# A change to a kernel

A Trainium2 kernel in raw Bass. Each change is traced through the code before it is run; then its result is given, and at the end why.

## The inputs

The reference program's inputs, by name, type and shape:

~~~text
x: float32 [64, 128, 256]
adj: float32 [64, 128, 128]
L0_gnn_Wq: float32 [256, 256]
L0_gnn_bq: float32 [256]
L0_gnn_Wk: float32 [256, 256]
L0_gnn_bk: float32 [256]
L0_gnn_Wv: float32 [256, 256]
L0_gnn_bv: float32 [256]
L0_gnn_Wo: float32 [256, 256]
L0_gnn_bo: float32 [256]
L0_gnn_g1: float32 [256]
L0_gnn_b1: float32 [256]
L0_gnn_g2: float32 [256]
L0_gnn_b2: float32 [256]
L0_gnn_Wf1: float32 [256, 1024]
L0_gnn_bf1: float32 [1024]
L0_gnn_Wf2: float32 [1024, 256]
L0_gnn_bf2: float32 [256]
L1_gnn_W1: float32 [256, 256]
L1_gnn_a_src1: float32 [8, 32]
L1_gnn_a_dst1: float32 [8, 32]
L1_gnn_g1: float32 [256]
L1_gnn_b1: float32 [256]
L1_gnn_W2: float32 [256, 256]
L1_gnn_a_src2: float32 [1, 256]
L1_gnn_a_dst2: float32 [1, 256]
L1_gnn_g2: float32 [256]
L1_gnn_b2: float32 [256]
~~~

## The kernel

This version passes the check below. Parts that the changes do not touch are left out, as marked.

~~~python
from contextlib import ExitStack
import concourse.bass as bass
from concourse import mybir
F32 = mybir.dt.float32
F32R = mybir.dt.float32r
ALU = mybir.AluOpType
ACT = mybir.ActivationFunctionType
AX = mybir.AxisListType.X
P = 128
D = 256
KT = D // P
G = 4
W4 = G * P
H = 8
HD = D // H
HA = HD + 1
FF = 4 * D
FT = FF // P
LOGIT_SCALE = HD ** -0.5
# ... lines 20 to 28 left out
def wait_for(eng, sem, value):
    if isinstance(value, int) and value <= 0:
        return
    eng.wait_ge(sem, value)
def build(nc, x, adj, wq, bq, wk, bk, wv, bv, wo, bo, g1, b1, g2, b2, wf1, bf1, wf2, bf2,
          w1, as1, ad1, lg1, lb1, w2, as2, ad2, lg2, lb2, out):
    NG = x.shape[0]
    NC = NG // G
    assert x.shape[1:] == (P, D) and NC >= 4 and NC % 2 == 0
    ctx = ExitStack()
    with ctx:
        def sb(name, shape, dt=F32):
            return ctx.enter_context(nc.sbuf_tensor(name, shape, dt))
        def sem(name):
            return ctx.enter_context(nc.semaphore(name))
        def psum(name):
            return ctx.enter_context(nc.psum_tensor(name, [P, 512], F32))
# ... lines 46 to 48 left out
        ident = sb("ident", [P, P])
# ... lines 50 to 54 left out
        for name, kt, n in (("wq", KT, D), ("wk", KT, D), ("wv", KT, D), ("wf1", KT, FF),
                            ("wf2", FT, D), ("w1", KT, D), ("w2", KT, D), ("wst1", KT, P), ("wst2", KT, P)):
# ... lines 57 to 73 left out
        half_row = sb("half_row", [P, 2])
# ... lines 75 to 80 left out
        xn = sb("xn", [P, G, D])
        xh = sb("xh", [P, KT, W4], F32R)
        xl = sb("xl", [P, KT, W4], F32R)
        REGION = 58 * 1024
        base_of_region = (nc.sbuf_base + 31) // 32 * 32
        sb("region", [P, REGION // 4 + 8])
        def overlay(base, limit):
            at = [base]
            def alloc(name, shape, dt=F32):
                t = nc.alloc_sbuf_tensor_at(name, shape, dt, offset=at[0])
                n = 4
                for d in shape[1:]:
                    n *= d
                at[0] += (n + 31) // 32 * 32
                assert at[0] <= limit, name
                return t
            return alloc
        o = overlay(base_of_x + NG * D * 2, base_of_x + NG * D * 4)
# ... lines 99 to 102 left out
        o = overlay(base_of_x + 3 * G * D * 4, base_of_x + NG * D * 2)
        scaled = {"wf1": o("wf1_g", [P, KT, FF]), "w1": o("w1_g", [P, KT, D]), "w2": o("w2_g", [P, KT, D])}
        prod = o("prod", [P, KT, D])
        wa = o("wa", [P, 2, 2, KT, H])
        wag = o("wag", [P, 2, 2, KT, H])
# ... lines 108 to 112 left out
        o = overlay(base_of_region, base_of_region + REGION)
        q_sb = [o(f"q{r}", [P, 2, W4]) for r in range(2)]
        k_sb = [o(f"k{r}", [P, 2, W4]) for r in range(2)]
        v_sb = [o(f"v{r}", [P, G * H * HA]) for r in range(2)]
        ft_sb = [o(f"ft{r}", [P, G, P]) for r in range(2)]
        e_sb = o("e_sb", [P, 2 * H, P])
        pt_sb = [o(f"pt_sb{r}", [P, 2 * H, P]) for r in range(2)]
        att = o("att", [P, D])
        att_t = o("att_t", [P, D])
        nmx = o("nmx", [P, 2 * H])
        rsum = o("rsum", [P, H])
        rinv = o("rinv", [P, H])
        b_wide = [o(f"b_wide{n}", [P, KT, P]) for n in range(3)]
        o = overlay(base_of_region, base_of_region + REGION)
        gh = o("gh", [P, FT, W4], F32R)
# ... lines 128 to 144 stand in the diff
        row_e = o("row_e", [P, W4])
        row_c = [o(f"row_c{r}", [P, W4]) for r in range(2)]
        inv = [o(f"inv{r}", [P, W4]) for r in range(2)]
        atc = o("atc", [P, G, D])
        crec = o("crec", [P, G, H])
        xhd = [xh, o("xh2", [P, KT, W4], F32R)]
        xld = [xl, o("xl2", [P, KT, W4], F32R)]
        CA, CB, CC, CD = 0, NC, 2 * NC, 3 * NC
        F = [psum("F0"), psum("F1")]
        BK = ctx.enter_context(nc.psum_tensor("BK", [P, 6, 512], F32))
        LE = BK[:, 0:4, :].rearrange("p r (q n) -> p r q n", n=P)
        O_ps = BK[:, 4, 0:H * HA].rearrange("p (h c) -> p h c", c=HA)
        D_O = (3, 4, 3, 4)
        ROW = {CC: F[1], CD: BK[:, 5, :]}
        def head_out(bank, h):
            return BK[:, bank, h * HA:h * HA + AVW]
        def head_in(t, g, h):
            return t[:, (g * H + h) * HA:(g * H + h) * HA + AVW]
        AT_ps = BK[:, 4, 0:D]
        WO_ps = BK[:, 5, 0:D]
# ... lines 165 to 173 left out
        ln_st, ln_mv, ln_ve, ln_rs, ln_xn, ln_t, ln_xh, ln_xl = (
            sem(n) for n in ("ln_st", "ln_mv", "ln_ve", "ln_rs", "ln_xn", "ln_t", "ln_xh", "ln_xl"))
# ... lines 176 to 187 left out
        c_gt, c_st_done, c_rows, c_rb, c_bqt, c_bq, c_h, c_hb, c_one, c_zero = (
            sem(n) for n in ("c_gt", "c_st_done", "c_rows", "c_rb", "c_bqt", "c_bq", "c_h", "c_hb", "c_one", "c_zero"))
        c_rp, c_lo, c_tms, c_ex = sem("c_rp"), sem("c_lo"), sem("c_tms"), sem("c_ex")
        c_pp, c_o, c_ev, c_rec, c_att, c_x = (sem(n) for n in ("c_pp", "c_o", "c_ev", "c_rec", "c_att", "c_x"))
        r_mn, r_far, r_sh, r_e, r_c, r_t, r_q = (sem(n) for n in ("r_mn", "r_far", "r_sh", "r_e", "r_c", "r_t", "r_q"))
        r_inv = [sem("r_inv0"), sem("r_inv1")]
# ... lines 194 to 196 left out
        EPS = {CA: eps_l0, CB: eps_l0, CC: eps_l1, CD: eps_l1}
        def nm_count(c, first):
            return c if first == CA else c - (CC - NC)
# ... lines 200 to 211 left out
        def hb_view(par, layer):
            if layer == 0:
                return hb[par][:, 0:G * H * HA].rearrange("p (g h c) -> p g h c", g=G, h=H)
# ... lines 215 to 223 left out
        def _(dve):
            def stats(c, i, g):
                dve.bn_stats(st[:, g, :], xs(i, g)).then_inc(ln_st, 1)
            def aggr(c):
                for g in range(G):
                    dve.bn_aggr(mv[:, g, :], st[:, g, :]).then_inc(ln_mv, 1)
            def normalise(c, i, graphs=range(G)):
                dve.wait_ge(ln_rs, c + 1)
                wait_for(dve, ln_t, c * KT)
                for g in graphs:
                    dve.tensor_scalar(xn[:, g, :], xs(i, g), mv[:, g, 0:1], rstd[:, g:g + 1],
                                      ALU.subtract, ALU.mult).then_inc(ln_xn, 1)
            def ln_lo(c):
                for kt in range(KT):
                    dve.wait_ge(ln_xh, c * KT + kt + 1)
                    dve.tensor_tensor(xl[:, kt, :], F[kt][:], xh[:, kt, :].bitcast(F32), ALU.subtract).then_inc(ln_xl, 1)
# ... lines 240 to 245 left out
            def split(name, gain_at):
                hi, lo, w = whl[name][0], whl[name][1], stage[name]
                kts = w.shape[1]
                for kt in range(kts):
                    if gain_at is None:
                        done(dve.tensor_copy(hi[:, kt, :], w[:, kt, :]))
                    else:
                        done(dve.tensor_scalar(hi[:, kt, :], w[:, kt, :], cols[:, gain_at + kt:gain_at + kt + 1], None, ALU.mult))
                settle()
                for kt in range(kts):
                    if gain_at is None:
                        done(dve.tensor_tensor(lo[:, kt, :], w[:, kt, :], hi[:, kt, :].bitcast(F32), ALU.subtract))
                    else:
                        done(dve.scalar_tensor_tensor(out=lo[:, kt, :], in0=w[:, kt, :], scalar=cols[:, gain_at + kt:gain_at + kt + 1],
                                                      in1=hi[:, kt, :].bitcast(F32), op0=ALU.mult, op1=ALU.subtract))
# ... lines 261 to 269 left out
            aggr(0)
# ... lines 271 to 351 left out
            def setup_biases():
                dve.wait_ge(setup_pe, 2)
                done(dve.tensor_tensor(bo_bc[:], BK[:, 3, 0:D], bo_bc[:], ALU.add))
                done(dve.tensor_tensor(bcol[:, 6:14], BK[:, 4, 6:14], cols[:, 14:22], ALU.add))
                done(dve.tensor_scalar(cb[0][:], marks[:, 6:7], FACTOR_SHIFT, None, ALU.mult))
                settle()
                done(dve.scalar_tensor_tensor(out=cb[0][:], in0=BK[:, 4, 14:15], scalar=-0.8, in1=cb[0][:], op0=ALU.mult, op1=ALU.add))
                done(dve.tensor_tensor(cb[1][:], BK[0:ROWS, 4, 15:16], scl[:], ALU.mult))
                done(dve.tensor_copy(c1_bc[:], BK[:, 5, 0:D]))
                done(dve.tensor_copy(c2_bc[:], BK[:, 5, D:2 * D]))
                setup_at["all"] = steps[0]
            def a_ft_out(i, par):
                dve.wait_ge(a_et, i + 1)
                f = ft_sb[par][:].rearrange("p g n -> p (g n)")
                dve.scalar_tensor_tensor(out=f, in0=F[0][:], scalar=1.0 / 3.0, in1=f, op0=ALU.add, op1=ALU.mult).then_inc(a_ft, 1)
            def a_max(sp, half):
                if half == 0:
                    dve.wait_ge(a_l, sp + 1)
                dve.tensor_reduce(nmx[:, half * H:(half + 1) * H].rearrange("p (r q) -> p r q", r=2), LE[:, 2 * half:2 * half + 2],
                                  AX, ALU.max, negate=True).then_inc(a_nm, 1)
            def a_pt_out(sp, par, pp, r):
                dve.wait_ge(a_tt, sp * 4 + (r + 1))
                f = ft_sb[par][:, 2 * pp:2 * pp + 2, :].unsqueeze(2).to_broadcast([P, 2, KT, P])
                dve.tensor_tensor(pt_sb[pp][:, 4 * r:4 * r + 4, :].rearrange("p (g t) n -> p g t n", t=KT),
                                  LE[:, r].rearrange("p (g t) n -> p g t n", t=KT), f, ALU.mult).then_inc(a_pt, 1)
            def a_norm(s):
# ... lines 378 to 383 left out
                dve.tensor_tensor(att[:].rearrange("p (h d) -> p h d", d=HD), O_ps[:, :, 0:HD],
                                  rinv[:].unsqueeze(2).to_broadcast([P, H, HD]), ALU.mult).then_inc(a_att, 1)
# ... lines 386 to 389 left out
            def a_stats(i, half, par, graphs):
                final = isinstance(i, int) and i == NC - 1
# ... lines 392 to 400 left out
            def a_step(i, half, par):
                first, tail = (isinstance(i, int) and i == n for n in (0, NC))
                for pp in range(2):
                    s, sp = i * G + (2 * pp - G), i * 2 + (pp - 2)
                    back = not (isinstance(s, int) and s < 2)
                    old = not (isinstance(s, int) and s < 3)
# ... lines 407 to 436 left out
                    if pp == 0 and not tail:
                        aggr(i + CA + 1)
# ... lines 439 to 447 left out
            def b_step(i, half, par):
                final = isinstance(i, int) and i == NC - 1
                nxt = 0 if final else i + 1
                for f in range(FT):
# ... lines 452 to 454 left out
                    dve.tensor_tensor(gl[:, f, :], gf[f % 2][:], gh[:, f, :].bitcast(F32), ALU.subtract).then_inc(b_gl, 1)
# ... lines 456 to 460 left out
                    if f == 2:
                        aggr(i + CB + 1)
# ... lines 463 to 465 left out
                for g in range(G):
                    dve.wait_ge(b_o, i * G + g + 1)
                    dve.wait_ge(b_xb, i * G + g + 1)
                    dve.tensor_tensor(xs(i, g), BK[:, 4 + g % 2, 0:D], xs(i, g), ALU.add).then_inc(b_x, 1)
            chunks(dve, b_step)
            def rows_max(i):
                dve.wait_ge(c_st_done, i + NC + 1)
                dve.tensor_reduce(tmx[:], ROW[CD][TROW:TROW + 24, :].rearrange("p (g n) -> p g n", n=P), AX, ALU.max).then_inc(c_rows, 1)
            def rows_cap(i):
                dve.wait_ge(c_ex, i + 1)
                dve.tensor_scalar(rb[0:ROWS, :], rb[0:ROWS, :], ROW_LIMIT, None, ALU.min).then_inc(c_rb, 1)
            def row_minima(i):
                dve.wait_ge(c_st_done, i + 1)
                dve.tensor_reduce(row_mn[:], ROW[CC][:].rearrange("p (g n) -> p g n", n=P), AX, ALU.min).then_inc(r_mn, 1)
            def row_shifts(i):
                dve.wait_ge(r_far, i + 1)
                dve.wait_ge(r_mn, i + 1)
                dve.scalar_tensor_tensor(out=row_sh[:], in0=row_mn[:], scalar=own_row[:, 0:1], in1=far_mx[:],
                                         op0=ALU.mult, op1=ALU.add).then_inc(r_sh, 1)
            def row_limits(i, par):
# ... lines 486 to 499 stand in the diff
                                  ALU.mult).then_inc(c_hb, 1)
            def far_stats(i):
                c = i + CC + 2
                wraps = isinstance(i, int) and i >= NC - 2
                nxt = i + 2 - NC if wraps else i + 2
                dve.wait_ge(ln_mv, c * G)
                if wraps:
                    dve.wait_ge(c_x, C_START + (nxt + 1) * G)
                for g in range(G):
                    stats(c, nxt, g)
# ... lines 510 to 521 stand in the diff
                wait_for(dve, c_att, i * G + C_START)
# ... lines 523 to 571 stand in the diff
                wait_for(dve, d_o, i * G)
                for g in range(G):
                    if g == G - 1:
                        wait_for(dve, ln_st, stats_done)
                    dve.scalar_tensor_tensor(out=pp[0][:, g, :], in0=BK[:, 0, g * P:(g + 1) * P],
                                             scalar=bq_sb[par][:, g, 16:17], in1=gts(i, g),
                                             op0=ALU.max, op1=ALU.mult).then_inc(d_pp, 1)
            def d_recip(i, g):
                dve.wait_ge(d_o, i * G + g + 1)
                dve.reciprocal(crec[:, g, 0:1], BK[:, D_O[g], D:D + 1]).then_inc(d_rec, 1)
            def d_norm(i, half, par, g):
# ... lines 583 to 586 left out
                dve.scalar_tensor_tensor(out=y_sb[par][:, g, :], in0=BK[:, D_O[g], 0:D], scalar=crec[:, g, 0:1],
                                         in1=xs(i, g), op0=ALU.mult, op1=ALU.add).then_inc(d_y, 1)
            def d_lo(i, par):
                for kt in range(KT):
                    dve.wait_ge(ln_xh, (i + CD) * KT + kt + 1)
                    dve.tensor_tensor(xld[par][:, kt, :], F[kt][:], xhd[par][:, kt, :].bitcast(F32), ALU.subtract).then_inc(ln_xl, 1)
            def c2_step(i, half, par):
                back = not (isinstance(i, int) and i == 0)
                more, ahead, far = (not (isinstance(i, int) and i >= NC - n) for n in (1, 2, 3))
                prev = (i - 1, half - (1 - par), 1 - par)
                if ahead:
                    dve.wait_ge(ln_nm, nm_count(i + CD + 1, CD))
                if back:
                    d_scale(i - 1, 1 - par, (i + CD + 3) * G if ahead else 0)
                elif ahead:
                    dve.wait_ge(ln_st, (i + CD + 3) * G)
                if ahead:
                    aggr(i + CD + 2)
# ... lines 605 to 607 left out
                if far:
                    dve.wait_ge(ln_mv, (i + CD + 3) * G)
                    stats(i + CD + 3, i + 3, 0)
# ... lines 611 to 613 left out
                if far:
                    stats(i + CD + 3, i + 3, 1)
# ... lines 616 to 620 left out
                if far:
                    stats(i + CD + 3, i + 3, 2)
                if back:
                    d_norm(*prev, 2)
                if more:
                    d_lo(i + 1, 1 - par)
                if back:
                    d_recip(i - 1, 3)
                if far:
# ... lines 630 to 635 stand in the diff
                stats(CD + 2, 2, g)
            chunks(dve, c2_step, tail=4)
            d_scale(NC - 1, 1)
            for g in range(G):
                d_recip(NC - 1, g)
                d_norm(NC - 1, NC // 2 - 1, 1, g)
        @block.sync
        def _(sp):
            def gate(sem, value):
                if isinstance(value, int) and value <= 0:
# ... lines 646 to 654 left out
            def load_a(i, half, par):
# ... lines 656 to 660 left out
                if isinstance(i, int) and i == 0:
# ... lines 662 to 666 left out
            def a_step(i, half, par):
                if not (isinstance(i, int) and i == NC - 1):
                    load_a(i + 1, half + par, 1 - par)
                if isinstance(i, int) and i == 1:
# ... lines 671 to 682 left out
            def c1_step(i, half, par):
                if not (isinstance(i, int) and i == NC - 1):
                    load_c(i + 1, 1 - par, CC)
            def c2_step(i, half, par):
                if not (isinstance(i, int) and i == 0):
                    gate(d_y, i * G)
                    sp.dma_start(out[bass.ds(i * G - G, G)].rearrange("g p d -> p g d"), y_sb[1 - par][:]).then_inc(y_out[1 - par], 16)
            load_c(0, 0, CC)
# ... lines 691 to 697 left out
        def _(pool):
            pool.sem_inc(c_att, C_START)
            pool.sem_inc(c_x, C_START)
            pool.memset(ident[:], 0.0).then_inc(s_ident, 1)
# ... lines 702 to 706 left out
            pool.affine_select(out=ident[:], in_=ident[:], compare_op=ALU.not_equal, fill=1.0, base=0,
# ... lines 708 to 714 left out
            def setup_gains():
                pool.wait_ge(w_in[2], 32)
                pool.wait_ge(w_in[1], 32)
                for name, gain_at in FF_L1:
                    if gain_at is not None:
                        w = stage[name]
                        pool.tensor_tensor(scaled[name][:], w[:],
                                           cols[:, gain_at:gain_at + KT].unsqueeze(2).to_broadcast([P, KT, w.shape[2]]),
                                           ALU.mult).then_inc(setup_pool, 1)
            def setup_lo():
                pool.wait_ge(setup_pool, 3)
                for n, (name, gain_at) in enumerate(FF_L1):
                    hi, lo = whl[name]
                    pool.wait_ge(setup_act, n + 1)
                    pool.tensor_tensor(lo[:], (stage if gain_at is None else scaled)[name][:],
                                       hi[:].bitcast(F32), ALU.subtract).then_inc(setup_pool, 1)
# ... lines 731 to 735 left out
            def neg_mean_of(c, first):
                pool.wait_ge(ln_rs, c + 1)
                pool.tensor_tensor(ve[:], mv[:, :, 0], rstd[:], ALU.mult).then_inc(ln_mr, 1)
                pool.wait_ge(ln_mr, nm_count(c, first))
                pool.tensor_tensor(neg_mr[:], zero_g[:], ve[:], ALU.subtract).then_inc(ln_nm, 1)
# ... lines 741 to 744 left out
            for first, last in ((CA, NC - 1), (CB, NC - 1), (CC, NC - 1), (CD, NC - 1)):
                def norms(i, half, par, first=first):
                    final = isinstance(i, int) and i == NC - 1
                    if first == CC:
                        add_bias(i, CC, c1_bc, c_xb)
                        if not (isinstance(i, int) and i < 2):
# ... lines 751 to 753 left out
                    if first == CA and not (isinstance(i, int) and i == 0):
                        add_bias(i, CA, bo_bc, a_xb)
                    if first == CD:
                        add_bias(i, CD, c2_bc, d_xb)
                        if not (isinstance(i, int) and i >= NC - 2):
                            pool.wait_ge(ln_xn, (i + CD + 2) * G)
                            rstd_of(i + CD + 2, EPS[CD])
                            neg_mean_of(i + CD + 2, CD)
                    elif first == CC:
                        pool.wait_ge(ln_xn, (i + CC + 2) * G)
                        rstd_of(i + CC + 2, EPS[CC])
                        neg_mean_of(i + CC + 2, CC)
# ... lines 766 to 780 left out
                def rows_lo(e, par):
                    pool.wait_ge(c_rp, e + 1)
                    pool.tensor_tensor(rp[par][32:40, :], rb[32:40, :], rp[par][32:40, :].bitcast(F32), ALU.subtract).then_inc(c_lo, 1)
                    pool.wait_ge(c_lo, e + 1)
                def residual_share(i, par):
                    for g in range(G):
                        pool.wait_ge(c_rec, i + 1)
                        wait_for(pool, c_x, i * G + C_START)
                        pool.tensor_tensor(atc[:, g, :].rearrange("p (h d) -> p h d", d=HD),
                                           o_sb[par][:, g, :].rearrange("p (h c) -> p h c", c=HA)[:, :, 0:HD],
                                           crec[:, g, :].unsqueeze(2).to_broadcast([P, H, HD]), ALU.mult).then_inc(c_att, 1)
# ... lines 792 to 796 left out
                if first == CC:
                    pool.wait_ge(ln_xn, (CC + 1) * G)
                    rstd_of(CC + 1, EPS[CC])
                    neg_mean_of(CC + 1, CC)
                chunks(pool, norms)
                if first == CC:
# ... lines 803 to 807 left out
        def _(act):
            for vec, at in small_cols:
                n = vec.shape[0] // P
                with nc.allow_non_contiguous_dma("a vector as columns"):
                    act.dma_start(cols[:, at:at + n], vec.rearrange("(k p) -> p k", p=P)).then_inc(w_in[3], 16)
# ... lines 813 to 816 left out
            def setup_hi():
                act.wait_ge(setup_pool, 3)
                act.wait_ge(w_in[1], 32)
                for name, gain_at in FF_L1:
                    act.activation(whl[name][0][:], (stage if gain_at is None else scaled)[name][:], ACT.Copy).then_inc(setup_act, 1)
            def ln_hi(c):
                for kt in range(KT):
                    act.wait_ge(ln_t, c * KT + kt + 1)
                    act.activation(xh[:, kt, :], F[kt][:], ACT.Copy).then_inc(ln_xh, 1)
            def a_adj(i, par):
                act.wait_ge(adj_t, i + 1)
                act.activation(ft_sb[par][:].rearrange("p g n -> p (g n)"), F[0][:], ACT.Exp,
                               bias=exp_bias[:, 0:1], scale=2.0).then_inc(a_et, 1)
            def a_qk_out(i, par, n):
                dst = (q_sb, k_sb)[n // 2][par][:, n % 2, :]
                act.wait_ge(a_qk, i * 4 + n + 1)
                act.activation(dst, F[(n + 1) % 2][:], ACT.Identity, bias=bcol[:, n:n + 1],
                               scale=LOGIT_SCALE if n < 2 else 1.0).then_inc(a_qkev, 1)
            def a_v_out(i, par, n):
                act.wait_ge(a_v, i * 2 + n + 1)
                for e in range(2):
                    r = act.activation(v_sb[par][:, (2 * n + e) * H * HA:(2 * n + e + 1) * H * HA].rearrange("p (h c) -> p h c", c=HA)[:, :, 0:HD],
                                       F[1 - n][:, e * D:(e + 1) * D].rearrange("p (h c) -> p h c", c=HD), ACT.Copy)
                r.then_inc(a_vev, 1)
            def a_exps(sp, r):
                if r % 2 == 0:
                    act.wait_ge(a_nm, sp * 2 + (r // 2 + 1))
                for q in range(4):
                    j = 4 * r + q
                    e = act.activation(e_sb[:, j, :], LE[:, r, q, :], ACT.Exp, bias=nmx[:, j:j + 1], scale=1.0)
                e.then_inc(a_e, 1)
            def a_att_copy(s):
                act.wait_ge(a_at, s + 1)
                wait_for(act, a_wo, s)
                act.activation(att_t[:], AT_ps, ACT.Copy).then_inc(a_ac, 1)
            def normalise(i, first, graphs):
                if isinstance(i, int) and i == NC - 1:
                    if first == CD:
# ... lines 855 to 861 left out
                for g in graphs:
                    act.activation(xn[:, g, :], xs(nxt, g), ACT.Identity, scale=rstd[:, g:g + 1],
                                   bias=neg_mr[:, g:g + 1]).then_inc(ln_xn, 1)
            def a_step(i, half, par):
                first, tail = (isinstance(i, int) and i == n for n in (0, NC))
                for pp in range(2):
                    s, sp = i * G + (2 * pp - G), i * 2 + (pp - 2)
                    back = not (isinstance(s, int) and s < 2)
# ... lines 870 to 913 left out
            def b_step(i, half, par):
                for f in range(FT):
# ... lines 916 to 919 left out
                    act.activation(gf[f % 2][:], BK[:, f % 4, :], ACT.Gelu, bias=bcol[:, 6 + f:7 + f])
                    act.activation(gh[:, f, :], BK[:, f % 4, :], ACT.Gelu, bias=bcol[:, 6 + f:7 + f]).then_inc(b_gh, 1)
                ln_hi(i + CB + 1)
            act.activation(warm[:], zero_g[:], ACT.Gelu)
            act.wait_ge(a_x, NG)
            chunks(act, b_step)
# ... lines 926 to 949 stand in the diff
                for to, of in ((0, 64), (64, 0)):
                    r = act.activation(far_mx[to:to + 64, :], row_mn[of:of + 64, :], ACT.Identity, bias=cb[0][of:of + 64, 0:1],
                                       scale=far_row[of:of + 64, 0:1])
                r.then_inc(r_far, 1)
            def row_exps(i):
                act.wait_ge(r_sh, i + 1)
                wait_for(act, r_c, i)
                for g in range(G):
# ... lines 958 to 969 stand in the diff
                normalise(i, CD, range(G))
                rows_shift(i)
                wait_for(act, c_lo, i)
                rows_exp(i)
                if not (isinstance(i, int) and i == NC - 1):
                    d_hi(i + 1, 1 - par)
                wait_for(act, d_bc, i - 1)
                act.wait_ge(c_rb, i + 1)
                act.activation(rp[par][0:ROWS, :], rb[0:ROWS, :], ACT.Copy).then_inc(c_rp, 1)
                bq_out(i, par, 1)
            def d_hi(i, par):
                for kt in range(KT):
                    act.wait_ge(ln_t, (i + CD) * KT + kt + 1)
                    act.activation(xhd[par][:, kt, :], F[kt][:], ACT.Copy).then_inc(ln_xh, 1)
            def rows_shift(i):
                act.wait_ge(c_rows, i + 1)
                act.activation(tms[0:24, :], tmx[:], ACT.Identity, bias=cb[1][0:24, 0:1], scale=msc[0:24, 0:1])
                act.activation(tms[32:40, :], tmx[0:8, :], ACT.Identity, bias=cb[1][0:8, 0:1],
                               scale=msc[0:8, 0:1]).then_inc(c_tms, 1)
            def rows_exp(i):
                act.wait_ge(c_tms, i + 1)
                for g in range(G):
                    r = act.activation(rb[0:ROWS, g * P:(g + 1) * P], ROW[CD][0:ROWS, g * P:(g + 1) * P], ACT.Exp, bias=tms[:, g:g + 1], scale=1.0)
                r.then_inc(c_ex, 1)
            def bq_out(i, par, layer):
                heads = (H, 1)[layer]
# ... lines 996 to 1001 stand in the diff
                act.activation(hb_view(par, layer)[:, :, :, D // heads], row[:, :, 8:8 + heads], ACT.Copy).then_inc(c_one, 1)
            def d_hb(i, par, n):
                e = i + NC
                act.wait_ge(c_bq, e + 1)
                act.wait_ge(c_h, e * 2 + 1 + n)
                for g in range(2 * n, 2 * n + 2):
                    r = act.activation(hb[par][:, g * (D + 1):g * (D + 1) + D],
# ... lines 1009 to 1015 stand in the diff
                    wait_for(act, c_att, (i - 1) * G + C_START)
                act.wait_ge(c_o, i * H + first + heads)
                act.activation(o_sb[par][:, :, first * HA:(first + heads) * HA],
# ... lines 1019 to 1027 stand in the diff
            chunks(act, c2_step)
            d_hb(NC - 1, 1, 1)
        @block.tensor
        def _(pe):
            def three(dst, w_hi, w_lo, m_hi, m_lo, start, stop):
                pe.matmul(dst, w_hi, m_hi, start=start, stop=False)
                pe.matmul(dst, w_hi, m_lo, start=False, stop=False)
                return pe.matmul(dst, w_lo, m_hi, start=False, stop=stop)
            def wide(dst, name, at):
                hi, lo = whl[name]
                for kt in range(KT):
                    r = three(dst, hi[:, kt, at:at + P], lo[:, kt, at:at + P], xh[:, kt, :], xl[:, kt, :], kt == 0, kt == KT - 1)
                return r
            def tall(dst, name, g, start, par=0):
                hi, lo = whl[name]
                for kt in range(KT):
                    n = slice(g * P, (g + 1) * P)
                    pe.matmul(dst, xhd[par][:, kt, n], hi[:, kt, :], start=start and kt == 0, stop=False, skip_group_check=True)
# ... lines 1046 to 1056 stand in the diff
                    r = pe.matmul(BK[0:rows, 4, col:col + 1], w[:, kt, m:m + width], cols[:, b_at + kt:b_at + kt + 1],
                                  start=(kt == 0), stop=(kt == KT - 1), skip_group_check=True)
                return r
            pe.wait_ge(w_in[3], 16 * len(small_cols))
            pe.wait_ge(w_in[0], 64)
            for n, name in enumerate(("wq", "wk", "wv")):
# ... lines 1063 to 1065 left out
            def setup_biases():
# ... lines 1067 to 1070 left out
                pe.wait_ge(setup_dve, setup_at["rows"])
                for layer, b_at in ((0, 22), (1, 26)):
                    bias_column(wc[:, layer], 0, P, b_at, P, 14 + layer)
                for n, (dst, name) in enumerate(((BK[:, 3, 0:D], "wo"), (BK[:, 5, 0:D], "w1"), (BK[:, 5, D:2 * D], "w2"))):
# ... lines 1075 to 1079 left out
            def a_proj(i, n):
                wait_for(pe, *(((ln_xl, (i + CA) * KT + 2)), (a_ft, i + 1), (a_qkev, i * 4 + 1), (a_qkev, i * 4 + 2))[n])
                wide(F[(n + 1) % 2][:], ("wq", "wk")[n // 2], (n % 2) * P).then_inc(a_qk, 1)
            def a_vproj(i, g):
                n, e = g // 2, g % 2
                pe.wait_ge(a_qkev, i * 4 + 3 + n)
                r = tall(F[1 - n][:, e * D:(e + 1) * D], "wv", g, e == 0)
                if e == 1:
                    r.then_inc(a_v, 1)
            def adj_turn(c, half, par, first):
                before = {CA: 0, CC: NC // 2}[first]
                pe.wait_ge(adj_ld[par], (half + 1 + before) * 16)
                pe.wait_ge(ln_xl, c * KT + 1)
                for g in range(G):
                    r = pe.transpose(F[0][:, g * P:(g + 1) * P], adj_in[par][:, g, :], ident[:])
                r.then_inc(adj_t, 1)
            def a_logits(sp, i, par, pp):
                pe.wait_ge(a_qkev, i * 4 + 4)
                wait_for(pe, a_pt, sp * 4)
                for g in range(2):
                    n = slice((2 * pp + g) * P, (2 * pp + g + 1) * P)
                    for t in range(KT):
                        for r in range(4):
                            rows = slice(r * HD, (r + 1) * HD)
                            m = pe.matmul(LE[:, r, 2 * g + t, :], q_sb[par][rows, t, n], k_sb[par][rows, t, n],
                                          start=True, stop=True, tile_position=(r * HD, 0))
                m.then_inc(a_l, 1)
            def a_turn(sp, r):
                pe.wait_ge(a_e, sp * 4 + (r + 1))
                for q in range(4):
                    m = pe.transpose(LE[:, r, q, :], e_sb[:, 4 * r + q, :], ident[:])
                m.then_inc(a_tt, 1)
            def a_av(s, sp, i, par, pp, g):
# ... lines 1113 to 1115 left out
                for h in range(H):
                    j, at = 4 * (h % 4) + 2 * g + h // 4, ((2 * pp + g) * H + h) * HA
                    for c in range(4):
                        rows = slice(c * HD, (c + 1) * HD)
                        m = pe.matmul(O_ps[rows, h, :], pt_sb[pp][:, j, rows], v_sb[par][:, at:at + HA],
                                      start=True, stop=True, tile_position=(0, c * HD))
                m.then_inc(a_o, 1)
            def a_attn_turn(s):
                pe.wait_ge(a_att, s + 1)
                for kt in range(KT):
                    m = pe.transpose(AT_ps[:, kt * P:(kt + 1) * P], att[:, kt * P:(kt + 1) * P], ident[:])
# ... lines 1127 to 1133 left out
            def a_step(i, half, par):
                first, tail = (isinstance(i, int) and i == n for n in (0, NC))
                for pp in range(2):
                    s, sp = i * G + (2 * pp - G), i * 2 + (pp - 2)
                    back = not (isinstance(s, int) and s < 2)
                    old = not (isinstance(s, int) and s < 3)
                    before = (i - 2, par, 1) if pp == 0 else (i - 1, 1 - par, 0)
                    if isinstance(i, int) and i == 1 and pp == 0:
# ... lines 1142 to 1144 left out
                    if pp == 0:
                        wait_for(pe, a_vev, i * 2)
                        ln_turn(i + CA)
# ... lines 1148 to 1199 left out
            def b_step(i, half, par):
                pe.wait_ge(ln_xl, (i + CB) * KT + 2)
                for f in range(FT):
                    wait_for(pe, b_gh, i * FT + (f - 3))
                    wide(BK[:, f % 4, :], "wf1", f * P).then_inc(b_h, 1)
                ln_turn(i + CB + 1)
                hi, lo = whl["wf2"]
                for g in range(G):
                    dst = BK[:, 4 + g % 2, 0:D]
# ... lines 1209 to 1212 left out
                        pe.matmul(dst, gh[:, f, n], hi[:, f, :], start=(f == 0), stop=False)
                        pe.matmul(dst, gl[:, f, n], hi[:, f, :], start=False, stop=False)
                        r = pe.matmul(dst, gh[:, f, n], lo[:, f, :], start=False, stop=(f == FT - 1))
                    r.then_inc(b_o, 1)
            pe.wait_ge(a_x, NG)
            pe.wait_ge(setup_act, setup_act_steps)
# ... lines 1219 to 1226 stand in the diff
            def c_st(i, first, kt, par=0):
                pe.wait_ge(ln_xl, (i + first) * KT + 2)
                hi, lo = whl[("wst1", "wst2")[(first - CC) // NC]]
                r = three(ROW[first][:], hi[:, kt, :], lo[:, kt, :], xhd[par][:, kt, :], xld[par][:, kt, :], kt == 0, kt == KT - 1)
                if kt == KT - 1:
                    r.then_inc(c_st_done, 1)
            def row_turn(i, par):
                pe.wait_ge(r_c, i + 1)
                for g in range(G):
                    r = pe.transpose(ROW[CC][:, g * P:(g + 1) * P], row_c[par][:, g * P:(g + 1) * P], ident[:])
                r.then_inc(r_t, 1)
            def c_b_turn(i):
                pe.wait_ge(c_rb, i + 1)
                for g in range(G):
                    r = pe.transpose(ROW[CD][:, g * P:(g + 1) * P], rb[:, g * P:(g + 1) * P], ident[:])
                r.then_inc(c_bqt, 1)
            def ratios(i, par, t):
                pe.wait_ge(r_inv[t], i + 1)
                wait_for(pe, c_pp, i * H + 4 * t)
                for g in range(G):
                    n = slice(g * P, (g + 1) * P)
                    for r in range(4):
                        rows = slice(r * 32, r * 32 + 4)
                        m = pe.matmul(BK[:, r, n], inv[t][rows, n], row_c[par][rows, n], start=True, stop=True, tile_position=(r * 32, 0))
                m.then_inc(r_q, 1)
            def c_av(i, par, h):
                k = h // 3
                first, heads = HEAD_GROUPS[k]
                pe.wait_ge(c_pp, i * H + h + 1)
                if h == 0:
                    pe.wait_ge(c_hb, i * 2 + 2)
                    pe.wait_ge(c_one, i + 1)
                if h == first:
                    wait_for(pe, c_ev, i * len(HEAD_GROUPS) + (k - 1))
                for g in range(G):
# ... lines 1262 to 1268 stand in the diff
            def c_h_out(g, par):
                r = tall(F[g // 2][:, (g % 2) * D:(g % 2 + 1) * D], "w1", g, g % 2 == 0, par)
                if g % 2 == 1:
# ... lines 1272 to 1309 stand in the diff
                wait_for(pe, d_pp, i * G)
                pe.matmul(BK[:, 0, :], sel[:], rp[par][:], start=True, stop=True).then_inc(d_bc, 1)
            def d_av(i, par, g):
                if g == 0:
                    pe.wait_ge(c_hb, (i + NC) * 2 + 2)
                    pe.wait_ge(c_one, i + NC + 1)
                pe.wait_ge(d_pp, i * G + g + 1)
                wait_for(pe, d_y, i * G + (g - 1))
                pe.matmul(BK[:, D_O[g], 0:D + 1], pp[0][:, g, :], hb[par][:, g * (D + 1):(g + 1) * (D + 1)],
                          start=True, stop=True).then_inc(d_o, 1)
            def d_h(i, par, g):
                r = tall(BK[:, 1 + g // 2, (g % 2) * D:(g % 2 + 1) * D], "w2", g, g % 2 == 0, par)
                if g % 2 == 1:
                    r.then_inc(c_h, 1)
            def c2_step(i, half, par):
                back = not (isinstance(i, int) and i == 0)
# ... lines 1326 to 1328 left out
                for kt in range(KT):
                    c_st(i, CD, kt, par)
                wait_for(pe, c_hb, (i + NC) * 2)
# ... lines 1332 to 1336 left out
                if not (isinstance(i, int) and i == NC - 1):
# ... lines 1338 to 1346 left out
            d_bcast(NC - 1, last)
            for g in range(G):
                d_av(NC - 1, last, g)
# ... lines 1350 to 1368 left out
~~~

## The check

Each version is built for the chip and then run in the instruction-level simulator with its race detector on. The run must end, and the outputs must be finite and agree with the reference within bounds. A version can fail by a data race, a semaphore race, a deadlock, NaN or inf, wrong values, a read of memory that it has not written, or a refusal by the build. The simulator fills memory that was never written with NaN and refuses most reads of bytes that still belong to an earlier tile.

## Change 1, to the kernel above

~~~diff
--- before.py
+++ after.py
@@ -128,17 +128,19 @@
         gl = o("gl", [P, FT, W4], F32R)
         gf = [o(f"gf{r}", [P, W4]) for r in range(2)]
         gt_all = overlay(at_wf1, at_wf1 + 4 * KT * FF * 4)("gt_all", [P, NG * P])
-        o = overlay(base_of_region, base_of_region + 2 * 4 * G * H * HA)
+        base_of_pp = base_of_region + 2 * 4 * G * H * HA
+        o = overlay(base_of_region, base_of_pp)
         y_sb = [o(f"y{r}", [P, G, D]) for r in range(2)]
+        o = overlay(base_of_pp + 5 * 4 * W4, base_of_pp + H * 4 * W4)
+        rb = o("rb", [P, W4])
+        rp = [o(f"rp{r}", [P, W4], F32R) for r in range(2)]
         o = overlay(base_of_region, base_of_region + REGION)
         o_sb = [o(f"o_sb{r}", [P, G, H * HA]) for r in range(2)]
+        pp = [o(f"pp{r}", [P, G, P]) for r in range(H)]
         hb = [o(f"hb{r}", [P, G * H * HA + AVW - HA]) for r in range(2)]
         bq_sb = [o(f"bqs{r}", [P, G, 24]) for r in range(2)]
-        rp = [o(f"rp{r}", [P, W4], F32R) for r in range(2)]
         tmx = o("tmx", [24, G])
         tms = o("tms", [ROWS, G])
-        rb = o("rb", [P, W4])
-        pp = [o(f"pp{r}", [P, G, P]) for r in range(4)]
         far_mx = o("far_mx", [P, G])
         row_mn = o("row_mn", [P, G])
         row_sh = o("row_sh", [P, G])
@@ -486,14 +488,9 @@
                 dve.wait_ge(r_e, i + 1)
                 wait_for(dve, r_q, i * 2 - 2)
                 dve.tensor_scalar(row_c[par][:], row_e[:], row_cap[:, 0:1], None, ALU.min).then_inc(r_c, 1)
-            def inverse_rows(i, par):
-                dve.wait_ge(r_c, i + 1)
-                wait_for(dve, r_q, i * 2 - 1)
-                for to, of in ((0, 64), (64, 0)):
-                    r = dve.tensor_scalar(inv[0][to:to + 64, :], row_c[par][of:of + 64, :], half_row[of:of + 64, 0:1], None, ALU.mult)
-                r.then_inc(r_inv[0], 1)
             def hb_out(e, par, n):
                 dve.wait_ge(c_h, e * 2 + n + 1)
+                wait_for(dve, c_o, (e - 1) * H)
                 dve.tensor_tensor(hb_view(par, 0)[:, 2 * n:2 * n + 2, :, 0:HD],
                                   F[n][:].rearrange("p (g h d) -> p g h d", g=2, h=H),
                                   bq_sb[par][:, 2 * n:2 * n + 2, 8:8 + H].unsqueeze(3).to_broadcast([P, 2, H, HD]),
@@ -510,12 +507,12 @@
             def lo_part(i, par):
                 for kt in range(KT):
                     dve.wait_ge(ln_xh, (i + CC) * KT + kt + 1)
-                    dve.tensor_tensor(xld[par][:, kt, :], F[kt][:], xhd[par][:, kt, :].bitcast(F32), ALU.subtract).then_inc(ln_xl, 1)
+                    dve.tensor_tensor(xld[par][:, kt, :], BK[:, kt, :], xhd[par][:, kt, :].bitcast(F32), ALU.subtract).then_inc(ln_xl, 1)
             def c_scale(i, h):
                 dve.wait_ge(r_q, i * 2 + h // 4 + 1)
                 dve.wait_ge(c_gt, i + 1)
-                wait_for(dve, c_o, i * H + (h - 3))
-                dve.scalar_tensor_tensor(out=pp[h % 4][:].rearrange("p g n -> p (g n)"), in0=BK[:, h % 4, :], scalar=1.0,
+                wait_for(dve, c_o, (i - 1) * H + (h + 1))
+                dve.scalar_tensor_tensor(out=pp[h][:].rearrange("p g n -> p (g n)"), in0=BK[:, h % 4, :], scalar=1.0,
                                          in1=gt_all[:, bass.ds(i * W4, W4)], op0=ALU.max, op1=ALU.mult).then_inc(c_pp, 1)
             def c_recip(i, par):
                 dve.wait_ge(c_ev, i * len(HEAD_GROUPS) + len(HEAD_GROUPS))
@@ -523,49 +520,49 @@
                 dve.reciprocal(crec[:], o_sb[par][:].rearrange("p g (h c) -> p g h c", c=HA)[:, :, :, HD]).then_inc(c_rec, 1)
             def c1_step(i, half, par):
                 back = not (isinstance(i, int) and i == 0)
+                if back:
+                    dve.wait_ge(c_bq, i)
+                    hb_out(i - 1, 1 - par, 1)
+                    c_scale(i - 1, 0)
+                    c_scale(i - 1, 1)
                 row_minima(i)
                 if back:
-                    c_scale(i - 1, 0)
+                    c_scale(i - 1, 2)
+                    c_scale(i - 1, 3)
                 row_shifts(i)
                 if back and not (isinstance(i, int) and i == 1):
                     c_recip(i - 2, par)
-                if back:
-                    for h in range(1, 4):
-                        c_scale(i - 1, h)
-                row_limits(i, par)
-                inverse_rows(i, par)
                 far_stats(i)
                 dve.wait_ge(ln_st, (i + CC + 3) * G)
                 dve.wait_ge(ln_nm, nm_count(i + CC + 1, CC))
+                if back:
+                    c_scale(i - 1, 4)
+                aggr(i + CC + 2)
+                row_limits(i, par)
+                if back:
+                    for h in range(5, H):
+                        c_scale(i - 1, h)
+                lo_part(i + 1, 1 - par)
                 dve.wait_ge(c_bq, i + 1)
                 hb_out(i, par, 0)
-                if back:
-                    c_scale(i - 1, 4)
-                    c_scale(i - 1, 5)
-                hb_out(i, par, 1)
-                aggr(i + CC + 2)
-                if back:
-                    c_scale(i - 1, 6)
-                    c_scale(i - 1, 7)
-                lo_part(i + 1, 1 - par)
             dve.wait_ge(b_x, NG)
             dve.memset(tms[:], 0.0).then_inc(c_zero, 1)
-            dve.memset(rb[:], 0.0).then_inc(c_zero, 1)
             for r in range(2):
                 dve.memset(hb[r][:, G * H * HA:], 0.0).then_inc(c_zero, 1)
-                dve.memset(rp[r][:].bitcast(F32), 0.0).then_inc(c_zero, 1)
-            dve.wait_ge(c_zero, 6)
             dve.wait_ge(ln_mv, (CC + 1) * G)
             for g in range(G):
                 stats(CC + 1, 1, g)
             dve.wait_ge(ln_st, (CC + 2) * G)
             aggr(CC + 1)
             chunks(dve, c1_step)
-            for h in range(H):
+            last = (NC - 1) % 2
+            hb_out(NC - 1, last, 1)
+            for h in range(4):
                 c_scale(NC - 1, h)
-                if h == 0:
-                    c_recip(NC - 2, NC % 2)
-            c_recip(NC - 1, (NC - 1) % 2)
+            c_recip(NC - 2, 1 - last)
+            for h in range(4, H):
+                c_scale(NC - 1, h)
+            c_recip(NC - 1, last)
             def d_scale(i, par, stats_done=0):
                 dve.wait_ge(c_bq, i + NC + 1)
                 dve.wait_ge(d_bc, i + 1)
@@ -630,6 +627,9 @@
                     stats(i + CD + 3, i + 3, 3)
                 if back:
                     d_norm(*prev, 3)
+            dve.wait_ge(c_o, NC * H)
+            for n in range(5, H):
+                dve.memset(pp[n][:], 0.0).then_inc(c_zero, 1)
             dve.wait_ge(c_x, C_START + 3 * G)
             dve.wait_ge(ln_mv, (CD + 2) * G)
             for g in range(G):
@@ -926,24 +926,24 @@
             act.activation(warm[:], zero_g[:], ACT.Exp)
             def c1_step(i, half, par):
                 back = not (isinstance(i, int) and i == 0)
-                if back and not (isinstance(i, int) and i == 1):
-                    c_out_copy(i - 2, par, 2)
                 normalise(i, CC, range(G))
                 far_minima(i)
+                if back and not (isinstance(i, int) and i == 1):
+                    c_out_copy(i - 2, par, 1)
+                    c_out_copy(i - 2, par, 2)
                 act.wait_ge(adj_t, i + NC + 1)
                 act.activation(gt_all[:, bass.ds(i * W4, W4)], F[0][:], ACT.Exp).then_inc(c_gt, 1)
                 row_exps(i)
+                hi_part(i + 1, 1 - par)
                 bq_out(i, par, 0)
+                inverse_rows(i, par, 0)
                 if back:
                     c_out_copy(i - 1, 1 - par, 0)
-                inverse_rows(i, par)
-                hi_part(i + 1, 1 - par)
-                if back:
-                    c_out_copy(i - 1, 1 - par, 1)
+                inverse_rows(i, par, 1)
             def hi_part(i, par):
                 for kt in range(KT):
                     act.wait_ge(ln_t, (i + CC) * KT + kt + 1)
-                    act.activation(xhd[par][:, kt, :], F[kt][:], ACT.Copy).then_inc(ln_xh, 1)
+                    act.activation(xhd[par][:, kt, :], BK[:, kt, :], ACT.Copy).then_inc(ln_xh, 1)
             def far_minima(i):
                 act.wait_ge(r_mn, i + 1)
                 wait_for(act, r_sh, i)
@@ -958,12 +958,12 @@
                     r = act.activation(row_e[:, g * P:(g + 1) * P], ROW[CC][:, g * P:(g + 1) * P], ACT.Exp, bias=row_sh[:, g:g + 1],
                                        scale=row_sign[:, 0:1])
                 r.then_inc(r_e, 1)
-            def inverse_rows(i, par):
+            def inverse_rows(i, par, t):
                 act.wait_ge(r_c, i + 1)
-                wait_for(act, r_q, i * 2)
+                wait_for(act, r_q, i * 2 - 1 + t)
                 for to, of in ((0, 64), (64, 0)):
-                    r = act.activation(inv[1][to:to + 64, :], row_c[par][of:of + 64, :], ACT.Copy, scale=half_row[of:of + 64, 1:2])
-                r.then_inc(r_inv[1], 1)
+                    r = act.activation(inv[t][to:to + 64, :], row_c[par][of:of + 64, :], ACT.Copy, scale=half_row[of:of + 64, t:t + 1])
+                r.then_inc(r_inv[t], 1)
             def c2_front(i, par):
                 if not (isinstance(i, int) and i == 0):
                     d_hb(i - 1, 1 - par, 1)
@@ -996,6 +996,7 @@
                 act.wait_ge(*((r_t, i + 1) if layer == 0 else (c_bqt, i + 1)))
                 row = ROW[(CC, CD)[layer]][:].rearrange("p (g c) -> p g c", c=P)
                 if layer == 0:
+                    wait_for(act, c_o, (i - 1) * H)
                     act.activation(bq_sb[par][:, :, 8:16], row[:, :, 8:16], ACT.Copy).then_inc(c_bq, 1)
                 else:
                     act.activation(bq_sb[par][:], row[:, :, 0:24], ACT.Copy).then_inc(c_bq, 1)
@@ -1009,7 +1010,7 @@
                                        BK[:, 1 + n, (g % 2) * D:(g % 2 + 1) * D],
                                        ACT.Copy, scale=bq_sb[par][:, g, 8:9])
                 r.then_inc(c_hb, 1)
-            act.wait_ge(c_zero, 6)
+            act.wait_ge(c_zero, 3)
             def c_out_copy(i, par, k):
                 first, heads = HEAD_GROUPS[k]
                 if k == 0:
@@ -1019,9 +1020,11 @@
                                BK[:, 4 + (par + k) % 2, 0:G * heads * HA].rearrange("p (g c) -> p g c", g=G), ACT.Copy).then_inc(c_ev, 1)
             chunks(act, c1_step)
             last = (NC - 1) % 2
+            c_out_copy(NC - 2, 1 - last, 1)
             c_out_copy(NC - 2, 1 - last, 2)
             for k in range(len(HEAD_GROUPS)):
                 c_out_copy(NC - 1, last, k)
+            act.wait_ge(c_zero, 6)
             def c2_step(i, half, par):
                 c2_front(i, par)
                 d_hb(i, par, 0)
@@ -1046,11 +1049,11 @@
                     pe.matmul(dst, xld[par][:, kt, n], hi[:, kt, :], start=False, stop=False, skip_group_check=True)
                     r = pe.matmul(dst, xhd[par][:, kt, n], lo[:, kt, :], start=False, stop=(kt == KT - 1), skip_group_check=True)
                 return r
-            def ln_turn(c):
+            def ln_turn(c, banks=F):
                 pe.wait_ge(ln_xn, c * G + G)
                 for kt in range(KT):
                     for g in range(G):
-                        r = pe.transpose(F[kt][:, g * P:(g + 1) * P], xn[:, g, kt * P:(kt + 1) * P], ident[:])
+                        r = pe.transpose(banks[kt][:, g * P:(g + 1) * P], xn[:, g, kt * P:(kt + 1) * P], ident[:])
                     r.then_inc(ln_t, 1)
             def bias_column(w, m, width, b_at, rows, col):
                 for kt in range(KT):
@@ -1219,8 +1222,8 @@
             pe.wait_ge(setup_pool, setup_pool_steps)
             chunks(pe, b_step)
             def c1_turn(i):
-                pe.wait_ge(c_hb, i * 2)
-                ln_turn(i + CC)
+                wait_for(pe, c_pp, (i - 2) * H + 6)
+                ln_turn(i + CC, [BK[:, kt, :] for kt in range(KT)])
             def c2_turn(i):
                 pe.wait_ge(ln_xl, (i + CD) * KT)
                 ln_turn(i + CD)
@@ -1262,7 +1265,7 @@
                     at = (g * heads + h - first) * HA
                     for c in range(4):
                         rows = slice(c * HD, (c + 1) * HD)
-                        r = pe.matmul(BK[rows, 4 + (par + k) % 2, at:at + HA], pp[h % 4][:, g, rows],
+                        r = pe.matmul(BK[rows, 4 + (par + k) % 2, at:at + HA], pp[h][:, g, rows],
                                       hb[par][:, (g * H + h) * HA:(g * H + h + 1) * HA],
                                       start=True, stop=True, tile_position=(0, c * HD))
                 r.then_inc(c_o, 1)
@@ -1272,38 +1275,40 @@
                     r.then_inc(c_h, 1)
             def c1_step(i, half, par):
                 back = not (isinstance(i, int) and i == 0)
+                far = back and not (isinstance(i, int) and i == 1)
+                if back:
+                    pe.wait_ge(ln_xl, (i + CC) * KT + 2)
+                    ratios(i - 1, 1 - par, 0)
+                    pe.wait_ge(c_hb, i * 2)
                 c_st(i, CC, 0, par)
                 c_st(i, CC, 1, par)
-                if back:
-                    ratios(i - 1, 1 - par, 0)
+                if far:
+                    for h in range(4, H):
+                        c_av(i - 2, par, h)
                 adj_turn(i + CC, half, par, CC)
                 if back:
-                    c_av(i - 1, 1 - par, 0)
-                    c_av(i - 1, 1 - par, 1)
+                    ratios(i - 1, 1 - par, 1)
                 pe.wait_ge(c_gt, i + 1)
                 c_h_out(0, par)
                 c_h_out(1, par)
+                c1_turn(i + 1)
                 row_turn(i, par)
                 if back:
-                    c_av(i - 1, 1 - par, 2)
-                    c_av(i - 1, 1 - par, 3)
-                    ratios(i - 1, 1 - par, 1)
+                    for h in range(4):
+                        c_av(i - 1, 1 - par, h)
                 pe.wait_ge(c_one, i + 1)
                 c_h_out(2, par)
                 c_h_out(3, par)
-                if back:
-                    c_av(i - 1, 1 - par, 4)
-                c1_turn(i + 1)
-                if back:
-                    for h in range(5, H):
-                        c_av(i - 1, 1 - par, h)
             pe.wait_ge(b_x, NG)
             chunks(pe, c1_step)
             last = (NC - 1) % 2
-            for t in range(2):
-                ratios(NC - 1, last, t)
-                for h in range(4 * t, 4 * t + 4):
-                    c_av(NC - 1, last, h)
+            pe.wait_ge(ln_xl, (CD + 1) * KT)
+            ratios(NC - 1, last, 0)
+            for h in range(4, H):
+                c_av(NC - 2, 1 - last, h)
+            ratios(NC - 1, last, 1)
+            for h in range(H):
+                c_av(NC - 1, last, h)
             def d_bcast(i, par):
                 pe.wait_ge(c_rp, i + 1)
                 pe.wait_ge(c_lo, i + 1)
~~~

### Trace

1. The hunks in order.
- Layout: `pp` grows from 4 to 8 tiles. `rb`, `rp0` and `rp1` move onto `base_of_pp + 5*4*W4` and up.
- DVE helpers: the DVE `inverse_rows` is removed, and `hb_out` gains a `c_o` wait.
- `lo_part` reads `BK[:, kt]`. `c_scale` uses `pp[h]` with a new `c_o` count.
- DVE `c1_step` is reordered. The `rb`/`rp` memsets and the `c_zero` 6 wait go from the prologue, and the tail is reordered.
- Before c2: memsets of `pp[5..7]` behind `c_o >= NC*H`.
- ACT: `c1_step` is reordered, `hi_part` reads BK, `inverse_rows` covers both t, `bq_out` gains a `c_o` wait, and `c_zero` is awaited at 3 and later 6.
- PE: `ln_turn` takes banks, `c1_turn` waits on `c_pp`, `c_av` reads `pp[h]`, and the step and tail are reordered.

2. Does the layout fit? `o_sb` is 2*4224 = 8448 B, so `pp` starts exactly at `base_of_pp` (8448 = 264*32). `pp` takes 16384, reaching 24832. `hb` takes 2*4224 plus a small AVW tail (33280 + tail), `bq_sb` 768 (34048), the five small tiles 160 (34208), `row_e` 2048, `row_c` 4096, `inv` 4096, `atc` 4096, `crec` 128, `xh2` 4096, `xl2` 4096: 56864 plus the tail. The limit is 59392, so 2528 B remain. AVW is left out, but each padding column costs 8 B over both `hb`, so only an AVW hundreds above HA would break it. `rb`, `rp0`, `rp1` coincide with `pp5`, `pp6`, `pp7`.

3. Are the aliased bytes valid in c2? DVE does `dve.wait_ge(c_o, NC * H)`, so every `c_av` has read its `pp`. The memsets then raise `c_zero` from 3 (one `tms`, two `hb`) to 6. ACT waits 6 before `c2_step`, whose `rows_exp` writes `rb` and whose `c_rp` copy writes `rp`. Pool and PE reach these through `c_rp`, `c_lo`, `c_rb`. The rows beyond ROWS hold zeros, as `d_bcast` needs. The early ACT wait of 3 matches the three prologue memsets; `tms` and the `hb` tails have no other DVE use there.

4. PE order in a middle step i: wait `ln_xl` (i+CC)*2+2; `ratios(i-1,0)`; wait `c_hb` 2i; `c_st`; `c_av(i-2,4..7)`; adjacency turn; `ratios(i-1,1)`; `c_h_out` 0,1; `c1_turn(i+1)`; `row_turn`; `c_av(i-1,0..3)`; `c_h_out` 2,3.

5. Can the transposes into BK0 and BK1 hit live ratios? `c1_turn(i+1)` waits `c_pp >= (i-1)*8+6`, meaning `c_scale(i-1,5)` is complete, so the second-half ratios in BK0 and BK1 are consumed. Scales 6 and 7 read BK2 and BK3. In reverse, `ratios(i-1,0)` waits for both `lo_part(i)` increments, each behind the matching `ln_xh`, so ACT and DVE have left BK0/1. It also waits `c_pp >= (i-1)*8`, clearing BK2/3. Both gates mean the row-tiled ratios and the full-array transposes never overwrite each other in a bank before ACT and DVE have read them. At i=0 the count is -2 and is skipped; `b_x` NG has already drained phase b.

6. F banks. `c_st(i)` writes F[1]; `c_hb >= 2i` covers `hb_out(i-1,1)`. `adj_turn` writes F[0], covered by the same wait. `c_h_out(0)` waits `c_gt`, `row_turn` waits `r_c` (behind `r_e`), `c_h_out(2)` waits `c_one`. No F writer is left unguarded.

7. Is `hb[par]` overwritten while the delayed `c_av(i-2,4..7)` reads it? `hb_out(i)` and `bq_out(i)` both wait `c_o >= (i-1)*8`, which is all eight heads of i-2. `hb_out(i-1,1)` now runs in step i and reads `bq_sb[1-par]`, whose next writer is `bq_out(i+1)`; that waits `c_o >= 8i`, and `c_av(i-1,0)` itself waits `c_hb` 2i. Closed.

8. `pp[h]` reuse: `c_scale(i-1,h)` waits `c_o >= (i-2)*8+h+1`, exactly the completion of `c_av(i-2,h)`. The output banks alternate by `(par+k)%2`, and group 3i+k waits for copies of all but the immediately preceding group. ACT still emits `c_ev` in group order: (i-2,1), (i-2,2), (i-1,0).

9. Inverse rows: `r_q >= 2i-1+t` is completion of `ratios(i-1,t)`, the last reader of `inv[t]`. Every partition is written by the two 64-row activations. `row_c[par]` is rewritten behind `r_q >= 2i-2`, after `ratios(i-2,1)`; `row_turn(i-2)` precedes that on PE, where the TensorE page states that matmuls complete in program order. The writer of `half_row` is left out, but ACT already read its column 1.

10. Does DVE step i deadlock? With i=2:
- `hb_out(1,1)` needs `c_h` 4, from PE step 1.
- `c_scale(1,0)` needs `r_q` 3: PE `ratios(1,0)`, which needs `ln_xl` of lo_part(2), `r_inv[0]` 2 and `c_pp` 8, all from step 1.
- `row_minima` needs `c_st` after `c_hb` 4, met.
- `c_recip(0)` needs `c_ev` 3. ACT copies (0,1) and (0,2) need `c_o` 6 and 8 from `c_av(0,4..7)`, which need `c_pp` 8 and, for head 6, `c_ev` 1 from step 1. Met.
- `c_scale(1,4)` needs `r_q` 4, issued after the adjacency turn; `r_inv[1]` is 2 and `c_pp` reaches 12.
- `row_limits` needs `r_e`, issued by ACT before `hi_part`.
- Scale 5 releases `c1_turn(3)` at `c_pp` 14, then `hi_part(3)` and `lo_part(3)`.
- `row_turn` follows with `r_c` set; ACT `bq_out` follows, releasing `hb_out(2,0)`.
- ACT `c_out_copy(1,0)` needs `c_o` 11 from PE `c_av(1,0..3)`, which need `c_hb` 4 and `c_ev` 2 and 3. Met.
No cycle appears.

11. First trips: at i=0 all back branches drop. At i=1 `far` is false, `ratios(0,0)` waits `r_inv[0]` 1, and `c_av(0,0..3)` leaves `c_o` 4; heads 4 to 7 are consumed at i=2.

12. Last trips: `c1_turn(NC)` is `ln_turn(CD)` with par 0, as NC is even; the PE tail waits `ln_xl` (CD+1)*2. Then `c_av(NC-2,4..7)` runs, ACT copies (NC-2,1),(NC-2,2), DVE `c_recip(NC-2)` passes, and scales 4 to 7 follow. All heads run and `c_o` reaches 8NC. `c_hb` is 2NC before `c_av(NC-1,0)`, so the later ACT increments to it come after the DVE ones.

13. Does moving `aggr(i+CC+2)` earlier overwrite `mv`? It stays behind `ln_st` (i+CC+3)*G and `ln_nm` of i+CC+1, so Pool has finished reading. The stride `xhd[1-par]` reuse is ordered by `ln_t` after all step i-1 matmuls.

14. Weighing: the riskiest new access is the LayerNorm transpose into BK0/BK1 between the ratio halves. It is closed by `wait_for(pe, c_pp, (i - 2) * H + 6)` on one side and `pe.wait_ge(ln_xl, (i + CC) * KT + 2)` on the other. The aliased `rb`/`rp` close through `c_o` NC*H and `c_zero` 6. No open fault remains on the printed lines; the forecast is that the version passes.

Verdict before the run: it passes the check (chance of passing: 85 in 100).

### Result

The version read memory that it had not written, or went out of bounds.

~~~text
RuntimeError: Attempt to read data for sbuf tensor rp0_98 (id: 110) accessed memory that's potentially conflicting with
  - pp6_108 (line 90, 
~~~

## Trying a fix

The message, cut after "line 90", says a read through `rp0` met bytes that still belong to `pp6`. The overlay puts `rb`, `rp0`, `rp1` on `pp5`, `pp6`, `pp7`. After `c_o >= NC*H` the change zeroes these bytes with `dve.memset(pp[n][:], 0.0)`, so every row still belongs to `pp`. ACT then writes through `rp0` only rows 0 to ROWS, and `d_bcast` reads all of `rp[par][:]`: the rows from ROWS up hold zeros, but under `pp6`. The removed prologue memsets had named `rb` and `rp`. A repair can write the zeros through the tiles that are read later. `rp1` has the same slip. The memsets must stay after the last `c_av`, since earlier zeros would be overwritten or would wipe out what `c_av` still reads from `pp`.

~~~diff
--- before.py
+++ after.py
@@ -629,6 +629,7 @@
                     d_norm(*prev, 3)
             dve.wait_ge(c_o, NC * H)
-            for n in range(5, H):
-                dve.memset(pp[n][:], 0.0).then_inc(c_zero, 1)
+            dve.memset(rb[:], 0.0).then_inc(c_zero, 1)
+            for r in range(2):
+                dve.memset(rp[r][:].bitcast(F32), 0.0).then_inc(c_zero, 1)
             dve.wait_ge(c_x, C_START + 3 * G)
             dve.wait_ge(ln_mv, (CD + 2) * G)
~~~

The same bytes are zeroed at the same place, now under the names that `c_b_turn` and `d_bcast` read. Three memsets remain, so `c_zero` still goes from 3 to 6 and the ACT wait holds. The `bitcast(F32)` form is the one the kernel used before. No space or order changes. The remaining risk is a fault later in c2 that the refused read hid, which seems small because c1 had already run through. Chance of passing: 90 in 100.

The patched version passed the check.

The run confirms that zeros written through `rb` and `rp` satisfy the check; `rb` and `rp1` were not tested apart, and the patched version was not run on a chip. The patch zeroes the same bytes at the same point with the same `c_zero` counts, so the program does the same as before and only the check is quiet. It gives up no overlap and no part of the change.

## Why change 1 failed

For most reads, a byte read through one tile must have been written through that tile since another tile last wrote it; the stated check supplies this rule. Before the change, `rb` and `rp` had bytes apart from `pp` and were zeroed in their own names.

The zeroed bytes are the same either way and the `c_zero` wait orders them, so by the code only the checker objects; a chip would read the same zeros (not run).

The trace in hindsight. Step 3 went wrong. Step 2 had rightly noted that `rb`, `rp0`, `rp1` coincide with `pp5` to `pp7`; step 3 took up those bytes and held that "The rows beyond ROWS hold zeros, as `d_bcast` needs." It checked the value and the order but assumed that a memset through `pp[n]` counts as a write of `rp`.

The printed lines `act.activation(rp[par][0:ROWS, :], rb[0:ROWS, :], ACT.Copy)` and `pe.matmul(BK[:, 0, :], sel[:], rp[par][:], start=True, stop=True)`, beside the removed `dve.memset(rp[r][:].bitcast(F32), 0.0)`, were enough to show partitions of `rp` that no printed line writes under that name. This rests on `ROWS` being below `P`, and the value of `ROWS` is not printed; the message names `rp0` but not the reading instruction, so `d_bcast` as the reader is taken from the printed lines.

Step 14 repeats the closure. The overlay in step 2 and the order by `c_o` and `c_zero` in step 3 hold, and the patched version keeps both.

To carry over. When a change lays two tiles over the same bytes, find for the bytes read through one tile a write through that same tile after the other one's last write, since this checker refuses most reads without one; a memset under the other name zeroes the bytes but does not hand them over to this checker.
